# A change to a kernel

A Trainium2 kernel in raw Bass. Each change is traced through the code before it is run; then its result is given, and at the end why.

## The inputs

The reference program's inputs, by name, type and shape:

~~~text
x: float32 [3125, 768]
src: int32 [53125]
dst: int32 [53125]
L0_gnn_W1: float32 [768, 2048]
L0_gnn_att_src1: float32 [4, 512]
L0_gnn_att_dst1: float32 [4, 512]
L0_gnn_b1: float32 [2048]
L0_gnn_W2: float32 [2048, 768]
L0_gnn_att_src2: float32 [1, 768]
L0_gnn_att_dst2: float32 [1, 768]
L0_gnn_b2: float32 [768]
L0_mix_w_qkv: float32 [2304, 768]
L0_mix_w_proj: float32 [768, 768]
L0_mix_b_proj: float32 [768]
L0_mix_proj_mat: float32 [256, 64]
L0_ffn_Wr: float32 [768, 8]
L0_ffn_br: float32 [8]
L0_ffn_W1: float32 [8, 768, 192]
L0_ffn_b1: float32 [8, 192]
L0_ffn_W2: float32 [8, 192, 768]
L0_ffn_b2: float32 [8, 768]
L0_ffn_ln_g: float32 [768]
L0_ffn_ln_b: float32 [768]
~~~

## The kernel

This version passes the check below. Parts that the changes do not touch are left out, as marked.

~~~python
from contextlib import ExitStack
import concourse.bass as bass
from concourse import mybir
F32 = mybir.dt.float32
F32R = mybir.dt.float32r
I32 = mybir.dt.int32
ALU = mybir.AluOpType
ACT = mybir.ActivationFunctionType
AX = mybir.AxisListType
P = 128
N = 3125
NT = (N + P - 1) // P
NP = NT * P
LAST = N - (NT - 1) * P
D = 768
KC = D // P
HEADS = 12
DH = D // HEADS
M = 256
VW = DH + 1
# ... lines 21 to 24 left out
HID = GH * GC
SLOPE = 0.2
TW = 32
TROW1 = D + 1 + 2 * GH
TROW2 = D + 3
SLOTS = 5
# ... lines 31 to 33 left out
BLOCK = 16
EP = 53760
EROOM = EP + CAP
DHID = 192
CTXW = HEADS * 2 * VW
MIXW = CTXW + NT * 2 * HEADS
def tile_pairs(eng, step, tiles=NT):
    pairs = tiles // 2
# ... lines 42 to 47 stand in the diff
def loads_first(eng, load, rest, start=lambda: None):
    pairs = NT // 2
    load(0, 0, True, False)
# ... lines 51 to 65 left out
class Pool:
    def __init__(self, nc, tag):
        self.nc, self.tag, self.stack, self.sems, self.blk = nc, tag, ExitStack(), [], None
    def __enter__(self):
        return self
    def __exit__(self, *exc):
# ... lines 72 to 75 left out
        if self.sems:
            nums = sorted(self.sems)
            starts = [n for n in nums if n - 1 not in nums]
            for first in starts:
                end = next(n for n in range(first, nums[-1] + 2) if n not in nums)
# ... lines 81 to 86 left out
    def bank(self, name):
        return self.stack.enter_context(self.nc.psum_tensor(f"{self.tag}_{name}", [P, 512], F32))
# ... lines 89 to 95 left out
        self.blk = ExitStack()
        return self.blk.enter_context(self.nc.Block())
def product3(pe, out, x_hi, x_lo, w_hi, w_lo, last=True):
    n = len(x_hi)
    for k in range(n):
        pe.matmul(out, x_hi[k], w_hi[k], start=(k == 0), stop=False)
        pe.matmul(out, x_hi[k], w_lo[k], start=False, stop=False)
        mm = pe.matmul(out, x_lo[k], w_hi[k], start=False, stop=(last and k == n - 1))
# ... lines 104 to 106 left out
def dash_pair(pe, banks, k_hi, k_lo, j, pj_h, pj_l, full):
    for i in range(2):
        for a, (x, w) in enumerate(((k_hi, pj_h), (k_hi, pj_l), (k_lo, pj_h))):
            for e in range(2):
                r = slice(e * DH, e * DH + DH)
                mm = pe.matmul(banks[e][:, M * i:M * i + M], x[r, j + i, :], w[r, :], start=(a == 0), stop=(a == 2))
# ... lines 113 to 115 left out
    S = 6
# ... lines 117 to 120 left out
        blk = s.block()
# ... lines 122 to 149 left out
def joint_weights(nc, io, keep, w_hi, w_lo):
    with Pool(nc, "lw") as s:
        w1 = [s.sb(f"w1{b}", [P, HID]) for b in range(2)]
        att = s.sb("att", [P, 2, HID])
# ... lines 154 to 159 left out
        blk = s.block()
# ... lines 161 to 201 left out
def phase_a(nc, io, dram, keep):
    WA = 3 * D + 2 * GH
    with Pool(nc, "a") as s:
        w_hi, w_lo = s.sb("w_hi", [P, KC, WA], F32R), s.sb("w_lo", [P, KC, WA], F32R)
        joint_weights(nc, io, keep, w_hi, w_lo)
        ident = keep["ident"]
# ... lines 208 to 218 left out
        bank = [s.bank(f"bank{i}") for i in range(8)]
# ... lines 220 to 230 left out
        blk = s.block()
# ... lines 232 to 313 left out
            def step(p, b, first, last):
                t = p * 2 + b
                if not last:
                    norm(t + 1, 1 - b, first and b == 0)
                    xt_low(t + 1, 1 - b, first and b == 0)
                if not (first and b == 0):
                    key_max(t - 1, False)
                qt_low(t, b, first)
                diag(t, b)
# ... lines 323 to 337 left out
            def step(p, b, first, last):
                t = p * 2 + b
                if not last:
                    rstd_of(t + 1)
                squares(t, b)
                if last:
                    ones = v[b][:, :].rearrange("p (h d) -> p h d", d=VW)[:, :, DH:VW]
                    pool.wait_ge(v_out[0], 48 * (NT // 2))
                    pool.memset(ones, 0.0).then_inc(ones_set, 1)
                    pool.wait_ge(ones_set, 5)
                    pool.memset(ones[0:LAST], 1.0).then_inc(ones_set, 1)
# ... lines 349 to 391 left out
        def _(pe):
            def x_transposes(t, b, first):
                pe.wait_ge(xn_done, t + 1)
                for g in range(2):
                    if not first:
                        pe.wait_ge(qlo_done, t * 4 - 8 + g + 2)
                    for i in range(3):
                        k = 3 * g + i
                        mm = pe.transpose(bank[g][:, P * i:P * i + P], xn[b][:, k * P:(k + 1) * P], ident[:, :])
# ... lines 401 to 429 left out
            def q_transposes(t, b, first, last):
                pe.wait_ge(qk_done, t * 3 + 3)
                for g in range(4):
# ... lines 433 to 440 left out
                    for i in range(3):
                        k = 3 * g + i
                        mm = pe.transpose(bank[[7, 0, 1, 7][g]][:, P * i:P * i + P], qk[b][:, k * P:(k + 1) * P],
# ... lines 444 to 446 left out
            def step(p, b, first, last):
                t = p * 2 + b
                products(t, b, first, (0, 1, 2))
                if not last:
                    x_transposes(t + 1, 1 - b, first and b == 0)
                products(t, b, first, (3, 4))
                if not (first and b == 0):
                    dash(t - 1, 1 - b, t)
                q_transposes(t, b, first, last)
            tile_pairs(pe, step)
            dash(NT - 1, 0, None)
def global_key_max(nc, keep):
    with Pool(nc, "gm") as s:
        col, row, one = s.sb("col", [P, 1]), s.sb("row", [1, 1]), s.sb("one", [1, P])
        pt, pb = s.bank("pt"), s.bank("pb")
        col_done, turned, row_done, spread = s.sem("col_done"), s.sem("turned"), s.sem("row_done"), s.sem("spread")
        one_set, neg_done, bias_done = s.sem("one_set"), s.sem("neg_done"), s.sem("bias_done")
        blk = s.block()
        @blk.vector
        def _(dve):
# ... lines 467 to 474 left out
            dve.tensor_scalar(keep["kbias"][:, :].rearrange("p (t h) -> p t h", h=HEADS), kd,
                              keep["negm"][:, 0:1], None, ALU.add).then_inc(bias_done, 1)
        @blk.tensor
        def _(pe):
            pe.wait_ge(col_done, 1)
            pe.transpose(pt[0:1, 0:P], col[:, :], keep["ident"][:, :]).then_inc(turned, 1)
            pe.wait_ge(row_done, 1)
            pe.wait_ge(one_set, 1)
            pe.matmul(pb[:, 0:1], one[0:1, :], row[0:1, 0:1], start=True, stop=True).then_inc(spread, 1)
class EdgeRanges:
    NB = EP // BLOCK
    ROWS = 120
    def __init__(self, nc, io, dram, keep, t):
        self.io, self.dram, self.keep = io, dram, keep
        NB, ROWS = self.NB, self.ROWS
        self.d, self.q = t.sb("d", [ROWS, EP // ROWS], I32), t.sb("q", [ROWS, EP // ROWS], I32)
        self.blk_min, self.blk_max = t.sb("blk_min", [ROWS, NB // ROWS]), t.sb("blk_max", [ROWS, NB // ROWS])
        self.every_min, self.every_max = t.sb("every_min", [P, NB]), t.sb("every_max", [P, NB])
        self.ramps, self.hit = t.sb("ramps", [P, 2, NB]), t.sb("hit", [P, NB])
        self.step_no, self.ends, self.span = t.sb("step_no", [P, 1]), t.sb("ends", [P, 2]), t.sb("span", [P, 1])
        self.ints = t.sb("ints", [P, 2], I32)
        self.span_row, self.span_max = t.sb("span_row", [1, P]), t.sb("span_max", [1, 1])
        (self.d_in, self.c_in, self.blocks_out, self.blocks_in, self.ints_out, self.ints_in, self.q_done, self.blk_done,
         self.hit_done, self.end_done, self.int_done, self.long_done) = (t.sem(n) for n in (
             "d_in", "c_in", "blocks_out", "blocks_in", "ints_out", "ints_in", "q_done", "blk_done", "hit_done",
             "end_done", "int_done", "long_done"))
    def fetch(self, sp):
        sp.dma_start(self.d[:, :], self.io["edges"][1, 0:EP].rearrange("(p c) -> p c", p=self.ROWS)).then_inc(self.d_in, 16)
    def blocks(self, dve):
        dve.wait_ge(self.d_in, 16)
        dve.tensor_scalar(self.q[:, :], self.d[:, :], 5, None, ALU.logical_shift_right).then_inc(self.q_done, 1)
        dve.wait_ge(self.q_done, 1)
# ... lines 507 to 524 stand in the diff
        dve.scalar_tensor_tensor(out=self.hit[:, :], in0=self.every_min[:, :], scalar=self.step_no[:, 0:1],
                                 in1=self.ramps[:, i, :], op0=ALU.is_le, op1=ALU.mult).then_inc(self.hit_done, 1)
        dve.wait_ge(self.hit_done, 2 * i + 1)
        dve.scalar_tensor_tensor(out=self.hit[:, :], in0=self.every_max[:, :], scalar=self.step_no[:, 0:1],
# ... lines 529 to 551 left out
def phase_b(nc, io, dram, keep):
    with Pool(nc, "b") as s:
# ... lines 554 to 564 left out
        blk = s.block()
        @blk.sync
        def _(sp):
            def step(p, b, first, last):
                t = p * 2 + b
                tt = sp.snap(t) if not first else t
                r = sp.snap(t * P) if not first else t * P
                if not first:
                    sp.wait_ge(dash_full, t * 6 - 6)
                sp.dma_start(kt_h[b][:, :, :].rearrange("p k n -> p (k n)").bitcast(F32),
                             dram["kt_h"][bass.ds(tt, 1), :, :].rearrange("a p n -> (a p) n")).then_inc(kt_in[b], 16)
                sp.dma_start(kt_l[b][:, :, :].rearrange("p k n -> p (k n)").bitcast(F32),
                             dram["kt_l"][bass.ds(tt, 1), :, :].rearrange("a p n -> (a p) n")).then_inc(kt_in[b], 16)
                if not first:
# ... lines 579 to 587 stand in the diff
            sp.dma_start(dram["mix"][:, CTXW:MIXW], keep["diag"][:, :]).then_inc(mix_out, 16)
            for i, n in enumerate(("pj_h", "pj_l")):
                sp.dma_start(dram["pj"][i, :, :], keep[n][:, :].bitcast(F32)).then_inc(mix_out, 16)
            sp.wait_ge(mix_out, 64)
        @blk.scalar
        def _(act):
            def step(p, b, first, last):
                t = p * 2 + b
                if not first:
                    act.wait_ge(ctx_done, t * 6 - 6)
                for g in range(6):
                    act.wait_ge(dash_full, t * 6 + g + 1)
                    for e in range(2):
                        h = 2 * g + e
                        act.activation(kp[b][:, h * M:(h + 1) * M], dash[(g + 2 * b) % 4][:, e * M:e * M + M],
                                       ACT.Exp, bias=keep["kbias"][:, bass.ds(t * HEADS + h, 1)]).then_inc(exp_done, 1)
            tile_pairs(act, step)
        @blk.vector
# ... lines 606 to 622 stand in the diff
                dve.tensor_copy(keep["ctx"][:, i * 6 * VW:(i + 1) * 6 * VW], cacc[i][:, 0:6 * VW]).then_inc(ctx_out, 1)
        @blk.tensor
        def _(pe):
            pe.wait_ge(z_set, 2)
            for i in range(4):
                pe.matmul(cacc[i][:, :], zl[:, :], zr[:, :], start=True, stop=True, skip_group_check=True)
# ... lines 629 to 635 left out
            def contexts(t, b, g):
# ... lines 637 to 639 left out
                for a, h in enumerate(group_heads(g)):
                    for m in range(2):
                        i = 2 * h + m
                        c = (2 * g + a) * M + m * P
                        mm = pe.matmul(cacc[i // 6][:, (i % 6) * VW:(i % 6 + 1) * VW], kp[b][:, c:c + P], vx[b][:, h * VW:(h + 1) * VW],
                                       start=False, stop=True, skip_group_check=True)
                mm.then_inc(ctx_done, 1)
            for g in (0, 2, 4):
                dashes(0, 0, g, True)
            def step(p, b, first, last):
                t = p * 2 + b
                for g in range(6):
                    contexts(t, b, g)
                    if not last and g % 2 == 0:
                        dashes(t + 1, 1 - b, g, False)
            tile_pairs(pe, step)
def setup(nc, io, keep, s):
    keep["ident"] = s.sb("ident", [P, P])
# ... lines 658 to 665 left out
        blk = t.block()
# ... lines 667 to 685 left out
        blk = t.block()
# ... lines 687 to 699 left out
def step_quads(eng, step, quads=NT):
# ... lines 701 to 707 left out
def aggregate_four_heads(nc, io, dram, keep):
    H, HD, TROW = GH, GH * TW, TROW1
    tab, ald_d = dram["tab1"], dram["ald1"]
    HALF = ((0, 384), (384, D + 1 - 384))
    with Pool(nc, "e") as s:
# ... lines 713 to 716 left out
        rows = [s.sb(f"rows{b}", [P, SLOTS, TROW]) for b in range(4)]
# ... lines 718 to 725 left out
        wt = s.sb2("wt", [P, SLOTS, HD])
# ... lines 727 to 731 left out
        num = [[s.bank(f"num{b}{i}") for i in range(2)] for b in range(2)]
# ... lines 733 to 742 left out
        blk = s.block()
# ... lines 744 to 766 left out
                def step(q, b, first, last):
                    edges(q, b, first)
                    if not (first and b == 0):
                        own_rows(*((q, b - 1) if b > 0 else (q - 1, 3)))
                    if last and b == 3:
                        own_rows(q, b)
# ... lines 773 to 777 left out
                def step(q, b, first, last):
                    T = q * 4 + b
                    pool.wait_ge(e_in[b], q * 16 + 16)
                    pool.sem_inc(gather_go, 1)
                    if not first:
                        pool.wait_ge(num_full, T * 2 - 6)
                        pool.sem_inc(gather_go, 1)
                    for c in range(SLOTS):
                        pool.indirect_dma_start(rows[b][:, c, :], None, tab,
                                                bass.IndirectOffsetOnAxis(ap=e[b][:, 0, c:c + 1], axis=0)).then_inc(rows_in[b], 16)
# ... lines 788 to 842 left out
                    dve.tensor_scalar(dg[:, :], keep["ident"][0:HD, 0:HD], m2[:, 0:1], None, ALU.mult).then_inc(dg_done, 1)
# ... lines 844 to 871 left out
                def step(q, b, first, last):
                    q1, b1 = (q, b + 1) if b < 3 else (q + 1, 0)
                    if not (last and b == 3):
                        logits(q1, b1)
                        maxima(q1, b1, last and b == 2)
                    if not (last and b == 3):
                        shift(q1, b1, first and b < 3)
                    if not (first and b == 0):
                        sums(*((q, b - 1) if b > 0 else (q - 1, 3)))
# ... lines 881 to 906 left out
                def step(q, b, first, last):
                    q1, b1 = (q, b + 1) if b < 3 else (q + 1, 0)
                    if not (last and b == 3):
                        exps(q1, b1)
                    if not (first and b == 0):
                        result(*((q, b - 1) if b > 0 else (q - 1, 3)))
# ... lines 913 to 924 left out
                def spread(q, b):
                    T = q * 4 + b
                    pe.wait_ge(dg_done, T + 1)
                    pe.wait_ge(shift_done, T)
                    pe.matmul(mrow[:, 0:HD], ones[0:HD, :], dg[:, :], start=True, stop=True).then_inc(mrow_full, 1)
# ... lines 930 to 944 left out
                def step(q, b, first, last):
                    q1, b1 = (q, b + 1) if b < 3 else (q + 1, 0)
                    for c in range(SLOTS):
                        work = {2: turn, 3: spread}.get(c) if not (last and b == 3) else None
                        sum_slot(q, b, c, first, lambda: work(q1, b1) if work else None)
# ... lines 950 to 954 left out
        ident = keep["ident"]
# ... lines 956 to 964 left out
        bias_done, turn_full, hi_done, lo_done, prod_full, r1_done, exp_done, elu_done = (s.sem(n) for n in (
            "bias_done", "turn_full", "hi_done", "lo_done", "prod_full", "r1_done", "exp_done", "elu_done"))
        blk = s.block()
# ... lines 968 to 994 left out
            def step(p, b, first, last):
                t = p * 2 + b
                for h in range(GH):
                    if not last:
                        high(t + 1, 1 - b, 2 * h, first and b == 0)
                        high(t + 1, 1 - b, 2 * h + 1, first and b == 0)
                    act.wait_ge(r1_done, t * 4 + h + 1)
                    if h == 0 and not first:
                        act.wait_ge(out_sem[b], t * 8 - 8 * b)
                    c = slice(h * GC, (h + 1) * GC)
                    act.activation(e[b][:, c], r1[:, c], ACT.Exp, bias=keep["minus_one"][:, 0:1]).then_inc(exp_done, 1)
# ... lines 1006 to 1082 left out
        blk = s.block()
# ... lines 1084 to 1116 left out
            def step(p, b, first, last):
                t = p * 2 + b
                for c in range(2):
                    if not last:
                        high(t + 1, 1 - b, 2 * c, first and b == 0)
                        high(t + 1, 1 - b, 2 * c + 1, first and b == 0)
                    if c == 0 and not first:
                        act.wait_ge(out_sem[b], t * 16 - 16 * b)
                    act.wait_ge(prod_full, t * 2 + c + 1)
                    act.activation(row[b][:, 384 * c:384 * c + 384], prod[c][:, 0:384], ACT.Copy).then_inc(row_done, 1)
# ... lines 1127 to 1138 left out
            def step(p, b, first, last):
                t = p * 2 + b
                if not last:
                    for g in range(4):
                        low(t + 1, 1 - b, g)
                dve.wait_ge(row_done, t * 2 + 2)
                for i in range(2):
                    dve.wait_ge(dot_done, t * 2 + i)
                    dve.tensor_tensor_reduce(junk[:, :], row[b][:, 0:D], a2[:, i, :], 1.0, 0.0, ALU.mult, ALU.add,
                                             row[b][:, D + 1 + i:D + 2 + i]).then_inc(dot_done, 1)
# ... lines 1149 to 1162 left out
            def step(p, b, first, last):
                t = p * 2 + b
                pe.wait_ge(lo_done, t * 4 + 4)
                for c in range(2):
                    if not (first and b == 0):
                        pe.wait_ge(row_done, t * 2 + c - 1)
                    ks, o = range(NK), slice(384 * c, 384 * c + 384)
                    product3(pe, prod[c][:, 0:384], [h_h[b][:, k, :] for k in ks], [h_l[b][:, k, :] for k in ks],
                             [w_hi[:, k, o] for k in ks], [w_lo[:, k, o] for k in ks]).then_inc(prod_full, 1)
                    if c == 0 and not last:
                        for g in range(4):
                            turns(t + 1, 1 - b, g, False)
            tile_pairs(pe, step)
def aggregate_general(nc, io, dram, keep, layer):
    H = GH if layer == 1 else 1
    HD = H * TW
    TROW = TROW1 if layer == 1 else TROW2
    tab, ald_d = dram[f"tab{layer}"], dram[f"ald{layer}"]
    HALF = ((0, 384), (384, D + 1 - 384))
    KD = 14
    with Pool(nc, f"x{layer}") as s:
        ids, pick, ones = s.sb("ids", [P, NP]), s.sb("pick", [P, 2 * GH]), s.sb("ones", [P, P])
        e, rows = s.sb("e", [P, 2, SLOTS], I32), s.sb("rows", [P, SLOTS, TROW])
        ald, own = s.sb("ald", [P, HD]), s.sb("own", [HD, TROW])
        mask, pen = s.sb("mask", [P, SLOTS, TW]), s.sb("pen", [P, SLOTS, TW])
        z, zmax, wt = s.sb("z", [P, SLOTS, HD]), s.sb("zmax", [P, HD]), s.sb("wt", [P, SLOTS, HD])
# ... lines 1189 to 1194 left out
        num = [s.bank(f"num{i}") for i in range(2)]
# ... lines 1196 to 1202 left out
        blk = s.block()
# ... lines 1204 to 1300 left out
                    chain(dve.tensor_scalar(dg[:, :], keep["ident"][0:HD, 0:HD], m2[:, 0:1], None, ALU.mult))
# ... lines 1302 to 1333 left out
        def _(pe):
            with pe.If(too_long(pe)):
                pe.wait_ge(ones_set, 1)
                def group(at, n, T):
                    pe.wait_ge(group_step, n * KD + 7)
                    pe.transpose(zt[0:HD, 0:P], zmax[:, :], keep["ident"][:, :]).then_inc(zt_full, 1)
# ... lines 1340 to 1342 left out
                    for c in range(SLOTS):
                        for i, (a, w) in enumerate(HALF):
                            mm = pe.matmul(num[i][0:HD, 0:w], wt[:, c, :], rows[:, c, a:a + w], start=(c == 0),
                                           stop=(c == SLOTS - 1))
                            if c == SLOTS - 1:
                                mm.then_inc(num_full, 1)
                groups(pe, lambda T: None, group, lambda T, n: None)
# ... lines 1350 to 1356 stand in the diff
    with Pool(nc, "m" if merged else "c") as s:
        pj_h, pj_l = s.sb("pj_h", [P, M], F32R), s.sb("pj_l", [P, M], F32R)
        mix = s.sb("mix", [P, MIXW])
        w = s.sb("w", [P, KC, D])
        qt_h, qt_l = s.sb2("qt_h", [P, KC, P], F32R), s.sb2("qt_l", [P, KC, P], F32R)
        qp, qpt = s.sb("qp", [P, HEADS * M]), s.sb2("qpt", [P, 4 * P])
        mx, nb, rdn = s.sb("mx", [P, 2]), s.sb2("nb", [P, HEADS]), s.sb("rdn", [P, HEADS])
        att, at = s.sb2("att", [P, D]), s.sb("at", [P, KC, P])
# ... lines 1365 to 1372 stand in the diff
         att_done, atr_full, at_done, proj_full, res_done) = (s.sem(n) for n in (
             "eps_set", "bias_done", "xb_done", "dash_full", "mx_done", "nb_done", "exp_done", "turn_full", "qpa_done",
             "qpd_done", "num_full", "rdn_done", "att_done", "atr_full", "at_done", "proj_full", "res_done"))
        if merged:
            ramp, ones = s.sb("ramp", [P, P]), s.sb("ones", [P, P])
            e = [s.sb(f"e{b}", [P, 2, S], I32) for b in range(4)]
            rows = s.sb("rows", [P, RING, TROW2])
            ald, own = s.sb2("ald", [P, P]), s.sb2("own", [P, TROW2])
            rel = s.sb("rel", [P, SLOTS, GR])
            other, z = s.sb("other", [P, SLOTS, GR, TW]), s.sb("z", [P, SLOTS, GR, TW])
            wt = s.sb2("wt", [P, SLOTS, GR, TW])
            zmax, dg = s.sb("zmax", [P, P]), s.sb("dg", [P, P])
            mcol, zs, zself, m2, dself, den, rden = (s.sb(n, [P, 1]) for n in ("mcol", "zs", "zself", "m2", "dself", "den", "rden"))
# ... lines 1386 to 1391 stand in the diff
             zself_done, m2_done, dg_done, dself_done, mrow_full, shift_done, wself_done, wt_done, slot_done, acc_done,
             den_done, rden_done, out_done) = (s.sem(n) for n in (
                 "ones_set", "gather_go", "rel_done", "other_done", "z1_done", "z2_done", "z3_done", "zmax_done", "zt_full",
                 "mcol_done", "zs_done", "zself_done", "m2_done", "dg_done", "dself_done", "mrow_full", "shift_done",
                 "wself_done", "wt_done", "slot_done", "acc_done", "den_done", "rden_done", "out_done"))
        blk = s.block()
# ... lines 1398 to 1401 left out
        def place(h, c):
            return (S * h + GR * c) % RING
        @blk.sync
        def _(sp):
            with sp.If(mine(sp)):
# ... lines 1407 to 1412 left out
                def load_x(t):
                    if t >= XR:
                        sp.wait_ge(stored[t % XR], 16 * (t // XR))
                    sp.dma_start(x[t % XR][:, :], io["x"][t * P:(t + 1) * P, :]).then_inc(x_in[t % XR], 16)
                def load_edges(h):
                    if h >= 4:
                        sp.wait_ge(z1_done, h - 3)
                    for k in range(GR):
                        lo = sp.value_load(keep["ranges"][0:1, 2 * (GR * h + k):2 * (GR * h + k) + 1], min_val=0, max_val=EP)
                        sp.dma_start(e[h % 4][:, :, k * SLOTS:(k + 1) * SLOTS],
                                     io["edges"][:, bass.ds(lo, CAP)].rearrange("s (p c) -> p s c", c=SLOTS)).then_inc(e_in[h % 4], 16)
                def load_own(h):
                    if h >= 2:
                        sp.wait_ge(acc_done, 2 * (h - 1))
                    sp.dma_start(ald[h % 2][:, :], dram["ald2"][h * P:(h + 1) * P, :].rearrange("d h -> (d h)").partition_broadcast(P)).then_inc(ald_in[h % 2], 16)
                    sp.dma_start(own[h % 2][:, :], tab[h * P:(h + 1) * P, :]).then_inc(own_in[h % 2], 16)
                def store(t):
                    if merged:
                        sp.wait_ge(out_done, t + 1)
                    else:
                        sp.wait_ge(res_done, 2 * t + 2)
                    sp.dma_start(dram["x2" if merged else "res"][t * P:(t + 1) * P, :], x[t % XR][:, :]).then_inc(stored[t % XR], 16)
# ... lines 1435 to 1437 left out
                for i, (buf, n) in enumerate(((pj_h, 0), (pj_l, 1))):
                    sp.dma_start(buf[:, :].bitcast(F32), dram["pj"][n, :, :]).then_inc(mix_in, 16)
                sp.dma_start(mix[:, :], dram["mix"]).then_inc(mix_in, 16)
                sp.dma_start(bias[:, :], io["bproj"].partition_broadcast(P)).then_inc(bias_in, 16)
                if merged:
                    sp.dma_start(att[1][:, :], io["b2"].partition_broadcast(P)).then_inc(bias_in, 16)
                    sp.dma_start(ramp[:, :], io["node_ids"][0:P].partition_broadcast(P)).then_inc(ramp_in, 16)
                load_x(0)
# ... lines 1446 to 1454 stand in the diff
                    if merged and t < NT:
                        load_own(t)
                    if t >= 2:
                        store(t - 2)
                for i in range(XR):
                    sp.wait_ge(stored[i], 16 * ((NT - i + XR - 1) // XR))
        @blk.gpsimd
        def _(pool):
            with pool.If(mine(pool)):
# ... lines 1464 to 1466 left out
                def gathers(h):
                    pool.wait_ge(e_in[h % 4], 16 * GR * (h // 4 + 1))
                    pool.sem_inc(gather_go, 1)
                    for c in range(SLOTS):
                        over = S * h + GR * c + GR - 1 - RING
                        if over >= 0:
                            pool.wait_ge(slot_done, over // GR + 1)
# ... lines 1474 to 1477 left out
                if merged:
                    gathers(0)
                    pool.wait_ge(bias_in, 32)
                    pool.tensor_tensor(bias[:, :], bias[:, :], att[1][:, :], ALU.add).then_inc(bias_done, 1)
                    pool.wait_ge(bias_done, 1)
                else:
                    pool.wait_ge(bias_in, 16)
                for t in range(NT):
                    pool.wait_ge(x_in[t % XR], 16 * (t // XR + 1))
                    pool.tensor_tensor(x[t % XR][:, :], x[t % XR][:, :], bias[:, :], ALU.add).then_inc(xb_done, 1)
# ... lines 1488 to 1490 left out
        def _(act):
            with act.If(mine(act)):
# ... lines 1493 to 1500 left out
                def spread_even(t, g):
                    act.wait_ge(turn_full, 6 * t + g + 1)
# ... lines 1503 to 1515 stand in the diff
                        act.wait_ge(acc_done, 2 * (h - 1))
                    act.activation(wself[h % 2][:, :], dself[:, :], ACT.Exp).then_inc(wself_done, 1)
                    act.wait_ge(shift_done, h + 1)
                    wf = wt[h % 2][:, :, :, :].rearrange("p c k n -> p (c k n)")
                    act.activation(wf, wf, ACT.Exp).then_inc(wt_done, 1)
                for g in range(6):
                    exps(0, g)
                for t in range(NT + 1):
                    for g in range(6):
                        if t < NT and g % 2 == 0:
# ... lines 1526 to 1535 stand in the diff
                dve.wait_ge(mix_in, 64)
                if merged:
# ... lines 1538 to 1550 left out
                def spread_odd(t, g):
                    dve.wait_ge(turn_full, 6 * t + g + 1)
                    if t or g >= 2:
                        dve.wait_ge(num_full, 6 * t + g - 1)
                    dve.tensor_scalar(qpt[1][:, :], turn[:, :], MIX_EPS, None, ALU.add).then_inc(qpd_done, 1)
                def residual(t, c):
                    if c == 0:
# ... lines 1558 to 1579 stand in the diff
                    if h:
                        dve.wait_ge(z1_done, h)
                    dve.tensor_scalar(rel[:, :, :], e[h % 4][:, 1, :].rearrange("p (k c) -> p c k", k=GR), -float(h * P), None,
                                      ALU.add).then_inc(rel_done, 1)
                    dve.wait_ge(rel_done, h + 1)
                    dve.tensor_tensor(other[:, :, :, :], rel[:, :, :].unsqueeze(3).to_broadcast(full),
                                      ramp[:, :].rearrange("p (k d) -> p k d", k=GR).unsqueeze(1).to_broadcast(full),
# ... lines 1587 to 1620 left out
                def edge_maxima(h):
# ... lines 1622 to 1631 left out
                    dve.tensor_scalar(dg[:, :], keep["ident"][:, :], m2[:, 0:1], None, ALU.mult).then_inc(dg_done, 1)
# ... lines 1633 to 1635 left out
                def edge_shift(h):
                    dve.wait_ge(mrow_full, h + 1)
                    if h >= 2:
                        dve.wait_ge(slot_done, SLOTS * (h - 1))
                    dve.tensor_tensor(wt[h % 2][:, :, :, :], z[:, :, :, :],
                                      zbank[:, P:2 * P].rearrange("p (k d) -> p k d", k=GR).unsqueeze(1).to_broadcast([P, SLOTS, GR, TW]),
                                      ALU.subtract).then_inc(shift_done, 1)
                def sums(h):
# ... lines 1644 to 1646 left out
                    dve.wait_ge(slot_done, SLOTS * (h + 1))
                    for i, (a, n) in reversed(list(enumerate(HALF))):
                        dve.scalar_tensor_tensor(out=acc[:, a:a + n], in0=own[h % 2][:, a:a + n], scalar=wself[h % 2][:, 0:1],
                                                 in1=out_b[i][:, 0:n], op0=ALU.mult, op1=ALU.add).then_inc(acc_done, 1)
                    dve.wait_ge(acc_done, 2 * h + 2)
                    dve.tensor_scalar(den[:, :], acc[:, D:D + 1], 1e-16, None, ALU.add).then_inc(den_done, 1)
                    dve.wait_ge(den_done, h + 1)
                    dve.reciprocal(rden[:, :], den[:, :]).then_inc(rden_done, 1)
                    dve.wait_ge(rden_done, h + 1)
                    dve.wait_ge(res_done, 2 * h + 2)
                    dve.scalar_tensor_tensor(out=x[h % XR][:, :], in0=acc[:, 0:D], scalar=rden[:, 0:1], in1=x[h % XR][:, :],
                                             op0=ALU.mult, op1=ALU.add).then_inc(out_done, 1)
                for g in range(6):
                    maxima(0, g)
                for t in range(NT + 1):
# ... lines 1662 to 1685 stand in the diff
                def dashes(t, g):
                    if g == 0:
# ... lines 1688 to 1691 left out
                def turns(t, g):
# ... lines 1693 to 1695 left out
                    elif t or g:
                        pe.wait_ge(qpd_done, 3 * t + g // 2)
                    for i in range(4):
                        mm = pe.transpose(turn[:, i * P:(i + 1) * P], qp[:, 2 * g * M + i * P:2 * g * M + (i + 1) * P], keep["ident"][:, :])
# ... lines 1700 to 1734 stand in the diff
                        pe.wait_ge(shift_done, h)
                    pe.transpose(zbank[:, 0:P], zmax[:, :], keep["ident"][:, :]).then_inc(zt_full, 1)
# ... lines 1737 to 1752 stand in the diff
                for g in (0, 2, 4):
                    dashes(0, g)
                for t in range(NT + 1):
                    for g in range(6):
                        if t + 1 < NT and g % 2 == 0:
                            dashes(t + 1, g)
                        if t < NT:
# ... lines 1760 to 1777 stand in the diff
    with Pool(nc, "i") as s:
        u_hi, u_lo = s.sb("u_hi", [P, KC, EH], F32R), s.sb("u_lo", [P, KC, EH], F32R)
        w_hi, w_lo = s.sb("w_hi", [P, NK, D], F32R), s.sb("w_lo", [P, NK, D], F32R)
        r_hi, r_lo = s.sb("r_hi", [P, KC, NEXP], F32R), s.sb("r_lo", [P, KC, NEXP], F32R)
        split_weights(nc, "is", [(io["eW1"][k * P:(k + 1) * P, :], u_hi[:, k, :], u_lo[:, k, :]) for k in range(KC)]
                      + [(io["eW2"][k * P:(k + 1) * P, :], w_hi[:, k, :], w_lo[:, k, :]) for k in range(NK)]
                      + [(io["Wr"][k * P:(k + 1) * P, :], r_hi[:, k, :], r_lo[:, k, :]) for k in range(KC)], EH)
        ident = keep["ident"]
# ... lines 1786 to 1804 left out
        c_in, x_in, out_sem = s.sem("c_in"), s.sem2("x_in"), s.sem2("out")
# ... lines 1806 to 1813 left out
        blk = s.block()
        RSTEPS = 11
        @blk.sync
        def _(sp):
# ... lines 1818 to 1820 left out
            def load(p, b, first, last):
                t = p * 2 + b
                r = sp.snap(t * P) if not first else t * P
                rows = LAST if last else P
# ... lines 1825 to 1828 left out
            def store(p, b, first, last):
                t = p * 2 + b
                r = sp.snap(t * P) if not first else t * P
                rows = LAST if last else P
# ... lines 1833 to 1846 left out
            def step(p, b, first, last):
                t = p * 2 + b
                if not last:
                    shifted(t + 1, 1 - b, first and b == 0)
                layernorm_rstd(pool, ymv, yvps, yrstd, keep["ln_eps"], keep["minus_half"], ymean_done, yvps_done, yrstd_done, t)
# ... lines 1852 to 2081 left out
    dram = {
        "tab1": scratch("tab1", (NP, TROW1)), "ald1": scratch("ald1", (NP, GH)), "vx": scratch("vx", (NP, HEADS * VW)),
        "res": scratch("res", (NP, D)), "agg1": scratch("agg1", (GH, NP, D)), "h1": scratch("h1", (NP, HID)),
        "tab2": scratch("tab2", (NP, TROW2)), "ald2": scratch("ald2", (NP, 1)), "x2": scratch("x2", (NP, D)),
    }
# ... lines 2087 to 2089 left out
        dram[n] = scratch(n, (NT, P, D))
    dram["mix"], dram["pj"] = scratch("mix", (P, MIXW)), scratch("pj", (2, P, M))
    keep = {}
# ... lines 2093 to 2118 left out
    io = {n: nc.dram_tensor(f"in_{n}", a.shape, mybir.dt.from_np(a.dtype), kind="ExternalInput").ap()
          for n, a in arrays.items()}
# ... lines 2121 to 2135 left out
    blocks = EP // BLOCK
# ... lines 2137 to 2150 left out
~~~

## The check

Each version is built for the chip and then run in the instruction-level simulator with its race detector on. The run must end, and the outputs must be finite and agree with the reference within bounds. A version can fail by a data race, a semaphore race, a deadlock, NaN or inf, wrong values, a read of memory that it has not written, or a refusal by the build. The simulator fills memory that was never written with NaN and refuses most reads of bytes that still belong to an earlier tile. The race detector takes semaphore waits and drains, with what follows from them, as order. Queue order serves between TensorE's matmuls and transposes, except in the row-tile case below; on another engine it does not order a compute instruction's write after an earlier compute instruction's read, whatever the distance. It also counts as data races, when nothing orders them, two engines on one PSUM bank and 32-partition quadrant, reads included; two matmuls from different row tiles of one tiling mode into one bank and quadrant; and two Pool instructions in which different Q7 cores both read or both write the same 16 partitions, the cores being counted from each operand's start partition. A wait on an engine's compute instruction covers its earlier compute instructions. Most reads of SBUF or PSUM bytes last written under another tensor's name are refused, padding included.

## Change 1, to the kernel above

~~~diff
--- before.py
+++ after.py
@@ -42,6 +42,15 @@
     step(0, 0, True, False)
     step(0, 1, True, False)
     with eng.Fori(1, pairs) as p:
+        step(p, 0, False, False)
+        step(p, 1, False, False)
+    step(pairs, 0, False, True)
+def few_then_pairs(eng, step, few=5):
+    pairs = NT // 2
+    for p in range(few):
+        for b in range(2):
+            step(p, b, p == 0, False)
+    with eng.Fori(few, pairs) as p:
         step(p, 0, False, False)
         step(p, 1, False, False)
     step(pairs, 0, False, True)
@@ -507,18 +516,21 @@
         qb = self.q[:, :].rearrange("p (b e) -> p b e", e=BLOCK)
         dve.tensor_reduce(self.blk_min[:, :], qb, AX.X, ALU.min).then_inc(self.blk_done, 1)
         dve.tensor_reduce(self.blk_max[:, :], qb, AX.X, ALU.max).then_inc(self.blk_done, 1)
-    def spread(self, sp):
-        sp.dma_start(self.ramps[:, :, :].rearrange("p s n -> p (s n)"),
-                     self.io["block_ramps"].rearrange("s n -> (s n)").partition_broadcast(P)).then_inc(self.c_in, 16)
-        sp.dma_start(self.step_no[:, :], self.io["steps"]).then_inc(self.c_in, 16)
-        sp.wait_ge(self.blk_done, 2)
-        for i, blk in enumerate((self.blk_min, self.blk_max)):
-            sp.dma_start(self.dram["blocks"][i, :].rearrange("(p c) -> p c", p=self.ROWS), blk[:, :]).then_inc(self.blocks_out, 16)
-        sp.wait_ge(self.blocks_out, 32)
-        for i, every in enumerate((self.every_min, self.every_max)):
-            sp.dma_start(every[:, :], self.dram["blocks"][i, :].partition_broadcast(P)).then_inc(self.blocks_in, 16)
+    def spread(self, sp, part):
+        if part == 0:
+            sp.dma_start(self.step_no[:, :], self.io["steps"]).then_inc(self.c_in, 16)
+            sp.wait_ge(self.blk_done, 2)
+            for i, blk in enumerate((self.blk_min, self.blk_max)):
+                sp.dma_start(self.dram["blocks"][i, :].rearrange("(p c) -> p c", p=self.ROWS), blk[:, :]).then_inc(self.blocks_out, 16)
+        elif part < 3:
+            sp.dma_start(self.ramps[:, part - 1, :], self.io["block_ramps"][part - 1, :].partition_broadcast(P)).then_inc(self.c_in, 16)
+        else:
+            sp.wait_ge(self.blocks_out, 32)
+            for i, every in ((0, self.every_min), (1, self.every_max)):
+                if part == 3 + i:
+                    sp.dma_start(every[:, :], self.dram["blocks"][i, :].partition_broadcast(P)).then_inc(self.blocks_in, 16)
     def end(self, dve, i):
-        dve.wait_ge(self.c_in, 32)
+        dve.wait_ge(self.c_in, 48)
         dve.wait_ge(self.blocks_in, 32)
         if i:
             dve.wait_ge(self.end_done, 1)
@@ -579,9 +591,10 @@
                     sp.wait_ge(ctx_done, t * 6 - 6)
                 sp.dma_start(vx[b][:, :], dram["vx"][bass.ds(r, P), :]).then_inc(vx_in[b], 16)
                 if first and b == 1:
-                    ranges.spread(sp)
-            ranges.fetch(sp)
-            tile_pairs(sp, step)
+                    ranges.fetch(sp)
+                if isinstance(p, int) and 0 < p < 4 and p * 2 + b < 7:
+                    ranges.spread(sp, p * 2 + b - 2)
+            few_then_pairs(sp, step)
             ranges.store_row(sp)
             sp.wait_ge(ctx_out, 4)
             sp.dma_start(dram["mix"][:, 0:CTXW], keep["ctx"][:, :]).then_inc(mix_out, 16)
@@ -606,17 +619,17 @@
         def _(dve):
             dve.memset(zl[:, :], 0.0).then_inc(z_set, 1)
             dve.memset(zr[:, :], 0.0).then_inc(z_set, 1)
-            ranges.blocks(dve)
             def step(p, b, first, last):
                 t = p * 2 + b
+                if isinstance(p, int) and p == 1 and b == 0:
+                    ranges.blocks(dve)
                 for g in range(6):
                     dve.wait_ge(exp_done, t * 12 + 2 * g + 2)
                     kg = kp[b][:, 2 * g * M:2 * (g + 1) * M]
                     dve.tensor_scalar(kg, kg, MIX_EPS, None, ALU.add).then_inc(kp_done, 1)
-                if first and b == 1:
-                    ranges.end(dve, 0)
-                    ranges.end(dve, 1)
-            tile_pairs(dve, step)
+                if isinstance(p, int) and p == 4:
+                    ranges.end(dve, b)
+            few_then_pairs(dve, step)
             ranges.longest(dve)
             dve.wait_ge(ctx_done, NT * 6)
             for i in range(4):
@@ -1350,7 +1363,7 @@
 def mix_out(nc, io, dram, keep, merged):
     GR = P // TW
     S = GR * SLOTS
-    RING = 28
+    RING = 32
     XR = 5
     HALF = ((0, 384), (384, D + 1 - 384))
     tab = dram["tab2"]
@@ -1365,8 +1378,7 @@
         x = [s.sb(f"x{i}", [P, D]) for i in range(XR)]
         bias, eps = s.sb("bias", [P, D]), s.sb("eps", [P, 1])
         dash, turn = [s.bank(f"dash{i}") for i in range(2)], s.bank("turn")
-        num = [s.bank(f"num{i}") for i in range(2)]
-        out_b = [s.bank(f"out{i}") for i in range(2)]
+        num, pj = s.bank("num"), s.bank("pj")
         mix_in, bias_in, q_in = s.sem("mix_in"), s.sem("bias_in"), s.sem2("q_in")
         x_in, stored = [s.sem(f"x_in{i}") for i in range(XR)], [s.sem(f"stored{i}") for i in range(XR)]
         (eps_set, bias_done, xb_done, dash_full, mx_done, nb_done, exp_done, turn_full, qpa_done, qpd_done, num_full, rdn_done,
@@ -1386,6 +1398,7 @@
             wself = s.sb2("wself", [P, 1])
             acc = s.sb("acc", [P, D + 1])
             zbank = s.bank("zbank")
+            out_b = [s.bank(f"out{i}") for i in range(2)]
             ramp_in, e_in = s.sem("ramp_in"), [s.sem(f"e_in{b}") for b in range(4)]
             ald_in, own_in, rows_in = s.sem2("ald_in"), s.sem2("own_in"), keep["rows_in"][1]
             (ones_set, gather_go, rel_done, other_done, z1_done, z2_done, z3_done, zmax_done, zt_full, mcol_done, zs_done,
@@ -1446,9 +1459,11 @@
                 sp.dma_start(w[:, :, :], io["wprojT"].rearrange("(k p) n -> p k n", p=P)).then_inc(mix_in, 16)
                 load_q(1)
                 load_x(1)
+                if merged:
+                    load_edges(1)
                 for t in range(NT + 2):
-                    if merged and t + 1 < NT:
-                        load_edges(t + 1)
+                    if merged and t + 2 < NT:
+                        load_edges(t + 2)
                     if t + 2 < NT:
                         load_q(t + 2)
                         load_x(t + 2)
@@ -1503,13 +1518,12 @@
                     if t or g >= 2:
                         act.wait_ge(num_full, 6 * t + g - 1)
                     act.activation(qpt[0][:, :], turn[:, :], ACT.Identity, bias=eps[:, 0:1]).then_inc(qpa_done, 1)
-                def att_turned(t):
-                    if t:
+                def att_turned(t, i):
+                    if t and i == 0:
                         act.wait_ge(proj_full, 2 * t)
-                    for i in range(2):
-                        act.wait_ge(atr_full, 2 * t + i + 1)
-                        act.activation(at[:, 3 * i:3 * i + 3, :].rearrange("p k n -> p (k n)"), out_b[i][:, 0:384],
-                                       ACT.Copy).then_inc(at_done, 1)
+                    act.wait_ge(atr_full, 2 * t + i + 1)
+                    act.activation(at[:, 3 * i:3 * i + 3, :].rearrange("p k n -> p (k n)"), pj[:, 0:384],
+                                   ACT.Copy).then_inc(at_done, 1)
                 def edge_exps(h):
                     act.wait_ge(dself_done, h + 1)
                     if h >= 2:
@@ -1526,10 +1540,10 @@
                             spread_even(t, g)
                         if t + 1 < NT:
                             exps(t + 1, g)
-                        if g == 1 and t >= 1:
-                            att_turned(t - 1)
-                    if merged and t >= 1:
-                        edge_exps(t - 1)
+                        if g in (1, 2) and t >= 1:
+                            att_turned(t - 1, g - 1)
+                    if merged and t < NT:
+                        edge_exps(t)
         @blk.vector
         def _(dve):
             with dve.If(mine(dve)):
@@ -1558,22 +1572,19 @@
                         dve.wait_ge(xb_done, t + 1)
                     dve.wait_ge(proj_full, 2 * t + c + 1)
                     o = slice(384 * c, 384 * c + 384)
-                    dve.tensor_tensor(x[t % XR][:, o], out_b[c][:, 0:384], x[t % XR][:, o], ALU.add).then_inc(res_done, 1)
-                def divide(t):
-                    dve.wait_ge(num_full, 6 * t + 6)
-                    if t:
-                        dve.wait_ge(att_done, 2 * t)
-                    for i in range(2):
-                        nv = num[i][:, 0:6 * VW].rearrange("p (h d) -> p h d", d=VW)
-                        dve.reciprocal(rdn[:, 6 * i:6 * i + 6].rearrange("p (h a) -> p h a", a=1), nv[:, :, DH:VW]).then_inc(rdn_done, 1)
-                    dve.wait_ge(rdn_done, 2 * t + 2)
-                    if t >= 2:
+                    dve.tensor_tensor(x[t % XR][:, o], pj[:, 0:384], x[t % XR][:, o], ALU.add).then_inc(res_done, 1)
+                def divide(t, i):
+                    dve.wait_ge(num_full, 6 * t + 2 * i + 2)
+                    if t or i:
+                        dve.wait_ge(att_done, 3 * t + i)
+                    nv = num[:, 0:4 * VW].rearrange("p (h d) -> p h d", d=VW)
+                    dve.reciprocal(rdn[:, 4 * i:4 * i + 4].rearrange("p (h a) -> p h a", a=1), nv[:, :, DH:VW]).then_inc(rdn_done, 1)
+                    dve.wait_ge(rdn_done, 3 * t + i + 1)
+                    if t >= 2 and i == 0:
                         dve.wait_ge(atr_full, 2 * t - 2)
-                    for i in range(2):
-                        nv = num[i][:, 0:6 * VW].rearrange("p (h d) -> p h d", d=VW)
-                        dve.tensor_tensor(att[t % 2][:, 384 * i:384 * i + 384].rearrange("p (h d) -> p h d", d=DH), nv[:, :, 0:DH],
-                                          rdn[:, 6 * i:6 * i + 6].unsqueeze(2).to_broadcast([P, 6, DH]),
-                                          ALU.mult).then_inc(att_done, 1)
+                    dve.tensor_tensor(att[t % 2][:, 256 * i:256 * i + 256].rearrange("p (h d) -> p h d", d=DH), nv[:, :, 0:DH],
+                                      rdn[:, 4 * i:4 * i + 4].unsqueeze(2).to_broadcast([P, 4, DH]),
+                                      ALU.mult).then_inc(att_done, 1)
                 def edge_logits(h):
                     full = [P, SLOTS, GR, TW]
                     dve.wait_ge(e_in[h % 4], 16 * GR * (h // 4 + 1))
@@ -1662,24 +1673,22 @@
                     for g in range(6):
                         if t + 1 < NT:
                             maxima(t + 1, g)
-                        if merged and g == 0 and t >= 2:
-                            sums(t - 2)
-                        if merged and g == 4 and t >= 1:
-                            edge_logits(t - 1)
                         if t < NT and g % 2 == 1:
                             spread_odd(t, g)
-                        if g == 4 and t >= 1:
-                            residual(t - 1, 0)
-                    if merged and t >= 1:
-                        edge_maxima(t - 1)
-                    if t >= 1:
-                        residual(t - 1, 1)
-                    if merged and t >= 1:
-                        edge_shift(t - 1)
+                        if t < NT and g in (2, 4):
+                            divide(t, g // 2 - 1)
+                        if t >= 1 and g in (3, 5):
+                            residual(t - 1, (g - 3) // 2)
+                        if merged and t < NT and g == 4:
+                            edge_logits(t)
+                        if merged and t < NT and g == 5:
+                            edge_maxima(t)
+                        if merged and t >= 1 and g == 5:
+                            sums(t - 1)
+                    if merged and t < NT:
+                        edge_shift(t)
                     if t < NT:
-                        divide(t)
-                if merged:
-                    sums(NT - 1)
+                        divide(t, 2)
         @blk.tensor
         def _(pe):
             with pe.If(mine(pe)):
@@ -1700,35 +1709,34 @@
                     mm.then_inc(turn_full, 1)
                 def heads_out(t, g):
                     pe.wait_ge((qpa_done, qpd_done)[g % 2], 3 * t + g // 2 + 1)
-                    if g == 0 and t:
-                        pe.wait_ge(att_done, 2 * t)
+                    if g % 2 == 0 and (t or g):
+                        pe.wait_ge(att_done, 3 * t + g // 2)
                     for a, h in enumerate(group_heads(g)):
                         for m in range(2):
-                            c = (h % 6) * VW
-                            mm = pe.matmul(num[h // 6][:, c:c + VW], qpt[g % 2][:, (2 * a + m) * P:(2 * a + m + 1) * P],
+                            c = (h % 4) * VW
+                            mm = pe.matmul(num[:, c:c + VW], qpt[g % 2][:, (2 * a + m) * P:(2 * a + m + 1) * P],
                                            ctx[:, (2 * h + m) * VW:(2 * h + m + 1) * VW], start=(m == 0), stop=(m == 1),
                                            skip_group_check=True)
                     mm.then_inc(num_full, 1)
-                def att_turns(t):
-                    pe.wait_ge(att_done, 2 * t + 2)
-                    if t:
-                        pe.wait_ge(res_done, 2 * t)
-                        if merged:
-                            pe.wait_ge(acc_done, 2 * t)
-                    for i in range(2):
-                        for j in range(3):
-                            k = 3 * i + j
-                            mm = pe.transpose(out_b[i][:, j * P:(j + 1) * P], att[t % 2][:, k * P:(k + 1) * P], keep["ident"][:, :])
-                        mm.then_inc(atr_full, 1)
-                def project(t, part):
-                    if part == 0:
+                def att_turns(t, i):
+                    if i == 0:
+                        pe.wait_ge(att_done, 3 * t + 3)
+                        if t:
+                            pe.wait_ge(res_done, 2 * t)
+                    else:
+                        pe.wait_ge(at_done, 2 * t + 1)
+                    for j in range(3):
+                        k = 3 * i + j
+                        mm = pe.transpose(pj[:, j * P:(j + 1) * P], att[t % 2][:, k * P:(k + 1) * P], keep["ident"][:, :])
+                    mm.then_inc(atr_full, 1)
+                def project(t, c):
+                    if c == 0:
                         pe.wait_ge(at_done, 2 * t + 2)
-                    c = part // 2
-                    for k in range(3 * (part % 2), 3 * (part % 2) + 3):
-                        mm = pe.matmul(out_b[c][:, 0:384], at[:, k, :], w[:, k, 384 * c:384 * c + 384], start=(k == 0),
-                                       stop=(k == KC - 1), skip_group_check=True)
-                    if part % 2 == 1:
-                        mm.then_inc(proj_full, 1)
+                    else:
+                        pe.wait_ge(res_done, 2 * t + 1)
+                    for k in range(KC):
+                        mm = pe.matmul(pj[:, 0:384], at[:, k, :], w[:, k, 384 * c:384 * c + 384], start=(k == 0), stop=(k == KC - 1))
+                    mm.then_inc(proj_full, 1)
                 def edge_turn(h):
                     pe.wait_ge(zmax_done, h + 1)
                     if h:
@@ -1737,16 +1745,17 @@
                 def edge_spread(h):
                     pe.wait_ge(dg_done, h + 1)
                     pe.matmul(zbank[:, P:2 * P], ones[:, :], dg[:, :], start=True, stop=True).then_inc(mrow_full, 1)
-                def edge_sums(h):
-                    pe.wait_ge(wt_done, h + 1)
-                    pe.wait_ge(res_done, 2 * h + 2)
-                    for c in range(SLOTS):
-                        for i, (a, n) in enumerate(HALF):
-                            for k in range(GR):
-                                mm = pe.matmul(out_b[i][k * TW:(k + 1) * TW, 0:n], wt[h % 2][:, c, k, :],
-                                               rows[:, place(h, c) + k, a:a + n], start=(c == 0), stop=(c == SLOTS - 1),
-                                               tile_position=(0, k * TW), skip_group_check=True)
-                        mm.then_inc(slot_done, 1)
+                def edge_sums(h, c):
+                    if c == 0:
+                        pe.wait_ge(wt_done, h + 1)
+                        if h:
+                            pe.wait_ge(acc_done, 2 * h)
+                    for i, (a, n) in enumerate(HALF):
+                        for k in range(GR):
+                            mm = pe.matmul(out_b[i][k * TW:(k + 1) * TW, 0:n], wt[h % 2][:, c, k, :],
+                                           rows[:, place(h, c) + k, a:a + n], start=(c == 0), stop=(c == SLOTS - 1),
+                                           tile_position=(0, k * TW), skip_group_check=True)
+                    mm.then_inc(slot_done, 1)
                 pe.wait_ge(mix_in, 64)
                 if merged:
                     pe.wait_ge(ones_set, 1)
@@ -1760,18 +1769,18 @@
                             turns(t, g)
                             if g:
                                 heads_out(t, g - 1)
-                        if g == 1 and t >= 1:
-                            att_turns(t - 1)
-                        if g >= 2 and t >= 1:
-                            project(t - 1, g - 2)
-                        if merged and g == 4 and t >= 1:
-                            edge_turn(t - 1)
-                    if merged and t >= 1:
-                        edge_spread(t - 1)
+                        if t >= 1 and g in (1, 2):
+                            att_turns(t - 1, g - 1)
+                        if t >= 1 and g in (3, 4):
+                            project(t - 1, g - 3)
+                        if merged and t < NT and g == 4:
+                            edge_turn(t)
+                        if merged and t >= 1 and g < SLOTS:
+                            edge_sums(t - 1, g)
+                    if merged and t < NT:
+                        edge_spread(t)
                     if t < NT:
                         heads_out(t, 5)
-                    if merged and t >= 1:
-                        edge_sums(t - 1)
 def phase_i(nc, io, dram, keep, out):
     EH = NEXP * DHID
     NK = EH // P
~~~

### Trace

**Step 1. Hunks in order.**
- `few_then_pairs`: static trips p=0..4, a loop 5..12, then a tail. Here NT=25 and `pairs`=12.
- `EdgeRanges.spread` is cut into parts 0..4. `ramps` takes two DMAs. `end` waits `c_in` 48.
- phase_b sync: `fetch` at t=1, parts at t=2..6. Vector: `blocks` at t=2, `end` at t=8 and 9.
- mix_out: `RING` 28 to 32. Banks become `num`, `pj`, and `out_b` only when merged.
- sync: `load_edges` runs one tile earlier.
- scalar: `att_turned` is split by half at g=1,2. `edge_exps(t)` replaces `edge_exps(t-1)`.
- vector: `residual` reads `pj`. `divide(t, i)` runs over four heads, with i=0,1 at g=2,4 and i=2 at the end. Edge work moves one tile earlier, and `sums(t-1)` moves to g=5.
- tensor: `heads_out`, `att_turns`, `project` and `edge_sums` follow the new banks and counts.

**Step 2. phase_b counts.** `p * 2 + b - 2` over t=2..6 gives parts 0..4, each once. `c_in` receives `step_no` plus two `ramps` DMAs, 48 in all, which matches the wait. Part 0 waits `blk_done` 2, and vector runs `blocks` at the start of t=2. That needs `d_in` 16, issued by sync at t=1, so there is no cycle. Part 3 waits `blocks_out` 32 after both stores. Vector's `end(0)` at t=8 needs `blocks_in` 32, issued at t=5 and 6. `sp.snap(t)` with an int t also occurs in the old tail `step(pairs, 0, False, True)`. This hunk is consistent.

**Step 3. PSUM banks.** Merged: 2 dash, turn, num, pj, zbank and 2 out_b make eight. Unmerged: five, and `out_b` is used there only inside edge functions. This fits.

**Step 4. Space.** RING 32 makes `rows` 32·771·4 = 98,688 bytes. The rest in bytes: pj pair 2,048, mix 8,640, w 18,432, qt 12,288, qp 12,288, qpt 4,096, att 6,144, at 3,072, x 15,360, bias 3,072, e 640, ald 1,024, own 6,168, rel 80, other and z 5,120, wt 5,120, ramp and ones 1,024, zmax and dg 1,024, acc 3,076. With `rows` this is 207,404, plus about 200 of small columns. The Trainium skill's SBUF page gives about 208 KiB usable, 212,992, leaving roughly 5.4 KB. `ident` takes 512 of it; which other `keep` tiles are live is on lines left out, so a refusal stays a small risk.

**Step 5. Ring.** Group G=5h+c occupies four of 32 slots. `over // GR + 1` is 5h+c-7, the completion of group G-8, whose slots it reuses. For h=2, c=0 the wait is 3, covering groups 0..2, and group 10 reuses group 2's place. Correct. The last group of tile h needs `slot_done` 5h-3, which PE reaches at g=1 of iteration h. Vector wants those rows at g=4, so nothing circles.

**Step 6. `num` in one bank.** Do four heads line up with two g values? `dash_pair` puts heads 2(j+i)+e in bank e, so g=0,1 carry heads 0..3, g=2,3 carry 4..7, and g=4,5 carry 8..11; `h % 4` fits. `divide(t,i)` waits `num_full` 6t+2i+2. The next even `heads_out` waits `att_done` 3t+g/2, which is the count after `divide(t, g/2-1)`. For t=1, g=0 it is 3, after `divide(0,2)`. PE writes and vector reads of the bank are ordered. `rdn` is guarded by `att_done` 3t+i and `rdn_done` 3t+i+1.

**Step 7. `pj` in one bank.** The sequence is `att_turns(t,0)` (waits `res_done` 2t), scalar copy, `att_turns(t,1)` (waits `at_done` 2t+1), copy, `project(t,0)` (waits `at_done` 2t+2), residual 0, `project(t,1)` (waits `res_done` 2t+1), residual 1. Each use waits for the previous reader. `project` has `start=(k == 0)` over k=0..5, so sums start cleanly.

**Step 8. Progress at t=1 and at the end.** Vector g=2 waits `num_full` 8 from `heads_out(1,1)`, which PE issues at g=2 after `turns(1,2)`; that needs vector's `spread_odd(1,1)` at g=1. Vector g=3 waits `proj_full` 1, PE's g=3. At g=4 PE's `edge_turn(1)` waits `zmax_done` 2, presumably from `edge_logits(1)`, on lines left out. Vector g=5 needs `edge_sums(0,4)` from PE g=4. At t=25 `residual(24)`, `edge_sums(24,·)` and `sums(24)` run inside the loop. No cycle shows.

**Step 9. Moved edge work.** `sums(h-1)` formerly preceded `edge_logits(h)`; it now follows `edge_maxima(h)`. Its `slot_done` wait implied that scalar had read the earlier `dself`. Whether `edge_maxima` has its own wait on `wself_done` is on lines left out. `edge_shift` keeps `slot_done` 5(h-1), and `edge_turn` keeps `shift_done`. Open, not decided.

**Step 10. Moved write of `att`.** `divide(1,0)` writes `att[1][:, 0:256]`. What else uses those bytes? In the merged variant sync does `dma_start(att[1][:, :], io["b2"]...)`, and Pool reads it: `pool.tensor_tensor(bias[:, :], bias[:, :], att[1][:, :], ALU.add).then_inc(bias_done, 1)`, after `gathers(0)`. What orders the vector write after that read? The printed `divide` waits for t=1, i=0 are `num_full` 8, `att_done` 3 and `rdn_done` 4; `atr_full` is waited on only from t=2. None comes from Pool.

Formerly `divide(1)` stood at the end of iteration 1, after `residual(0, 0)` with `dve.wait_ge(xb_done, t + 1)`. `xb_done` 1 follows `pool.wait_ge(bias_done, 1)`, so that wait covered both the DMA and the Pool read. Now `divide(1,0)` is at g=2, while `residual(0,0)` is at g=3.

**Step 11. Another path?** Vector's earlier Pool-derived waits would be the rows of `gathers(0)`, issued before the bias addition, so they do not cover it. Rows of `gathers(1)` are needed only at g=4 of iteration 1. Before the `heads_out(1,1)` whose `num_full` 8 the write waits for, PE reaches `att_turns(0,0)`, `edge_sums(0,0)` and `edge_sums(0,1)`, through `att_done` and `wt_done`; none depends on `bias_done` or `xb_done`. Scalar's copies depend on `atr_full`. `sums(0)` comes at g=5. `bias_in` is printed as a wait only on Pool. Vector's setup lines 1538 to 1550 are partly unseen; a bias wait there would have been redundant before. The write is unordered against Pool's read.

**Step 12. Weighing.** Counts, banks and phase_b hold. The small space margin and the unseen `dself` wait are lesser doubts. The certain ordering loss is `att[1]`: the detector, which asks for order rather than timing, should report vector's `divide(1,0)` write against Pool's `tensor_tensor` read. The forecast is a data race in merged mix_out.

Verdict before the run: it fails with a data race (chance of passing: 17 in 100).

### Result

The version failed with a data race.

~~~text
RaceCondition: Single-core race (core 0)
WRITE(m_att1) without proper synchronization with prior op READ(m_att1) which is Pool instruction #612, but this WRITE is only synchronized with Pool instructions through #591.
Prior Instruction I-9976 :  PL TensorTensor wait:S[m_bias_in]>=32 out=[dt.float32@m_bias_set:[[768, 128], [1, 768]]] in=[dt.float32@m_bias_set:[[768, 128], [1, 768]], dt.float32@m_att1_set:[[768, 128], [1, 768]]] op=AluOpType.add  update:S[m_bias_done]++1
Current Instruction I-12978 : DVE TensorTensor wait:S[m_rdn_done]>=4 out=[dt.float32@m_att1_set:[[768, 128], [1, 256]]] in=[dt.float32@m_num_set:[[512, 128], [65, 4], [1, 64]], dt.float32@m_rdn_set:[[12, 128], [1, 4], [0, 64]]] op=AluOpType.mult  update:S[m_att_done]++1
~~~

## Trying a fix

Step 10 found this. Pool #612, the `bias` addition waiting `m_bias_in` 32, reads `m_att1`; vector's I-12978, `divide(1, 0)`, waits only `m_rdn_done` 4 and knows Pool through #591. The write needs `bias_done` 1, supplied in `divide` without moving it back.

~~~diff
--- before.py
+++ after.py
@@ -1581,4 +1581,6 @@
                     dve.reciprocal(rdn[:, 4 * i:4 * i + 4].rearrange("p (h a) -> p h a", a=1), nv[:, :, DH:VW]).then_inc(rdn_done, 1)
                     dve.wait_ge(rdn_done, 3 * t + i + 1)
+                    if merged and t == 1 and i == 0:
+                        dve.wait_ge(bias_done, 1)
                     if t >= 2 and i == 0:
                         dve.wait_ge(atr_full, 2 * t - 2)
~~~

`bias_done` 1 follows Pool's read, and Pool had waited for both bias loads, so the write follows the b2 load too. Pool reaches the addition after `gathers(0)`, which needs nothing from iteration 1, so no cycle arises. The doubt of step 9 looks closed: `edge_sums(t-1, 0)` waits `wt_done`, and the later `num_full` carries that to vector before `edge_logits(t)`. A fault hidden on left-out lines remains the main risk. Chance of passing: 83 in 100.

The patched version passed the check.

The run confirms the wait: with it the whole check passes, though the patched version was not run on a chip. The patch cures the fault and keeps `divide(1, 0)` at g=2; it gives up only an overlap of that write, and of vector's work behind it, with Pool's start-up addition.

## Why change 1 failed

The deciding rule comes from the check: a write must be ordered after an earlier read by another engine, and being issued late is not order. In the passing kernel `residual(0, 0)` protected these bytes with `dve.wait_ge(xb_done, t + 1)`, a wait meant for `x`. The Trainium skill's architecture page calls unsynchronised access to one memory a real hazard, so a chip could corrupt `bias`; not run.

The trace in hindsight. Steps 10 and 11 decided it: the write, the Pool read, the lost `xb_done` wait and the t=1, i=0 trip agree with the message.

Step 1 is false in "a loop 5..12": the tail is p=12 (t=24), so the loop runs p=5..11, giving 10+14+1=25 tiles.

Step 6's head grouping, step 8's "presumably from `edge_logits(1)`" and step 11's Pool-derived row waits rested on left-out lines or a guess. The message closes, for Pool's read, the open point on lines 1538 to 1550, all of which are left out, since vector was ordered only through #591.

Step 9's `dself` doubt could be closed from printed lines. Scalar posts `wt_done` t after its read of `dself`; PE waits for that in `edge_sums(t - 1, 0)` at g=0, before the `heads_out(t, 1)` whose `num_full` 6t+2 vector awaits at g=2, ahead of `edge_maxima(t)`. The patched version passes with the same ring, banks and edge order, so the space margin of step 4 was no fault under this check either.

To carry over. When a change moves a write to an earlier place on its engine, list the earlier uses of its bytes, setup loads and their readers included, and check that some order still puts the write after each of them. The wait that did so before may have served another operand.
